# A change to a kernel

A Trainium2 kernel in raw Bass. Each change is traced through the code before it is run; then its result is given, and at the end why.

## The inputs

The reference program's inputs, by name, type and shape:

~~~text
x: float32 [128, 128, 128]
adj: float32 [128, 128, 128]
nodemask: float32 [128, 128]
L0_gnn_W1: float32 [5, 128, 256]
L0_gnn_b1: float32 [5, 256]
L0_gnn_W2: float32 [5, 256, 128]
L0_gnn_b2: float32 [5, 128]
L0_gnn_fusion_w: float32 [5]
L0_ffn_Wg: float32 [8, 128]
L0_ffn_bg: float32 [8]
L0_ffn_W1: float32 [8, 512, 128]
L0_ffn_b1: float32 [8, 512]
L0_ffn_W2: float32 [8, 128, 512]
L0_ffn_b2: float32 [8, 128]
L1_gnn_W: float32 [128, 128]
L1_gnn_b: float32 [128]
L1_ffn_sW1: float32 [128, 128]
L1_ffn_sb1: float32 [128]
L1_ffn_sW2: float32 [128, 128]
L1_ffn_sb2: float32 [128]
L1_ffn_sW3: float32 [128, 128]
L1_ffn_sb3: float32 [128]
L1_ffn_eW1: float32 [4, 128, 128]
L1_ffn_eb1: float32 [4, 128]
L1_ffn_eW2: float32 [4, 128, 64]
L1_ffn_eb2: float32 [4, 64]
L1_ffn_eW3: float32 [4, 64, 128]
L1_ffn_eb3: float32 [4, 128]
L1_ffn_gW: float32 [128, 4]
L1_ffn_gb: float32 [4]
~~~

## The kernel

This version passes the check below. Parts that the changes do not touch are left out, as marked.

~~~python
import numpy as np
import concourse.bass as bass
from concourse import mybir
from contextlib import ExitStack
F32 = mybir.dt.float32
F16 = mybir.dt.float16
F32R = mybir.dt.float32r
I32 = mybir.dt.int32
U16 = mybir.dt.uint16
ALU = mybir.AluOpType
ACT = mybir.ActivationFunctionType
AX = mybir.AxisListType
P = 128
B = 128
N = P
D = P
R = 4
W = R * P
GROUPS = [list(range(25)), [0, 1, 2, 3, 4, 5, 6, 7, 8], [0, 9, 10, 11, 12, 13, 14], [6, 7, 8, 12, 13, 14],
          [3, 4, 5, 9, 10, 11]]
GN = [len(g) for g in GROUPS]
GPT = [P // n for n in GN]
GB = [-(-(-(-B // k)) // R) for k in GPT]
GOFF = [sum(GN[:g]) for g in range(len(GROUPS))]
GR = sum(GN)
NG = max(GN)
NGB = sum(GB)
GHID = 256
E0 = 8
H0 = 512
HC = H0 // P
TILE = 512
NT = (2 * B * N + E0 * (TILE - 1)) // TILE
NTP = NT
# ... lines 35 to 37 left out
NCOL = NTP * R
WW = HC * P + HC * D
# ... lines 40 to 46 stand in the diff
def consts():
    i = np.arange(P)
    ident = np.eye(P, dtype=np.float32)
# ... lines 50 to 54 left out
    before = (i[:, None] < i[None, :]).astype(np.float32)
    b8 = (np.arange(E0)[None, :] < np.arange(E0)[:, None]).astype(np.float32)
    cf = np.concatenate([
# ... lines 58 to 65 stand in the diff
        P * (1.0 - (i[:, None] // E0) % 2).astype(np.float32),
        -((i[:, None] // E0) % 2).astype(np.float32),
# ... lines 68 to 70 left out
        np.broadcast_to(np.arange(P, dtype=np.float32), (P, P)),
        np.broadcast_to(np.arange(NCOL, dtype=np.float32), (P, NCOL)),
    ], axis=1).astype(np.float16)
    selp = np.zeros((2 * R * E1, R, 2, P), np.float32)
    for k in range(R):
# ... lines 76 to 82 stand in the diff
CH_U, CH_1, CH_I, CH_H = 0, P, 2 * P, 3 * P
CH_W = 3 * P + NCOL
def build(nc, x_tok, x_grp, a_grp, w_grp, fus, wg, bg, w_exp, a_t, w_gcn, b_gcn, mask_t,
          w_s, b_s, e_w1, e_w2, e_w3, b_e, b_out, gw, gb, cf_d, ch_d, sel_d, selp_d, out):
    xln_d = nc.dram_tensor("xln_scratch", (B * N, D), F32, kind="Internal").ap()
    y_d = nc.dram_tensor("expert_rows_scratch", (NTP * TILE, D), F32, kind="Internal").ap()
    c_d = [nc.dram_tensor(f"group_rows_scratch{g}", (GB[g] * R * GPT[g] * GN[g], D), F32, kind="Internal").ap()
           for g in range(len(GROUPS))]
    top = ExitStack()
    with top:
        def alloc(ctx, name, shape, dt=F32):
            return ctx.enter_context(nc.sbuf_tensor(name, shape, dt))
        def bank(ctx, name, shape, dt=F32):
            return ctx.enter_context(nc.psum_tensor(name, shape, dt))
        def sem(name):
            return top.enter_context(nc.semaphore(name))
        def pair(name):
            return [sem(name + "_even"), sem(name + "_odd")]
# ... lines 101 to 123 left out
        xtok = alloc(top, "xtok", [P, B, D])
        cf = alloc(top, "cf", [P, CF_W])
        ch = alloc(top, "ch", [P, CH_W], F16)
# ... lines 127 to 161 stand in the diff
        wgt = alloc(early, "wgt", [P, E0])
        bgs = alloc(early, "bgs", [P, E0])
        an = [alloc(early, f"an{p}", [P, 2 * R, N]) for p in range(2)]
# ... lines 165 to 170 stand in the diff
            order = [(0, 0), (1, 0), (2, 0), (3, 0), (4, 0), (0, 1), (0, 2), (1, 1), (0, 3), (2, 1), (0, 4), (3, 1),
                     (4, 1), (0, 5), (1, 2), (0, 6)]
            item = [sum(GB[:g]) + b for g, b in order]
            need = [max(min(t for t, (g, b) in enumerate(order)
                            if g == h and (b + 1) * R * GPT[g] >= min(B, RG * (i + 1)))
# ... lines 176 to 182 stand in the diff
            fw = alloc(ctx, "fw", [P, 5])
# ... lines 184 to 196 left out
            yt = alloc(ctx, "yt", [P, W])
            ht = alloc(ctx, "ht", [P, 2, W])
# ... lines 199 to 205 stand in the diff
            tv = [alloc(ctx, f"tv{k}", [P, RG]) for k in range(3)]
# ... lines 207 to 224 left out
            loaded = pair("g_loaded")
            set_ = sem("g_set")
# ... lines 227 to 240 left out
            y_done = sem("g_y_done")
# ... lines 242 to 244 left out
            h_done = sem("g_h_done")
# ... lines 246 to 248 left out
            o_done = sem("g_o_done")
            os_ready = sem("g_os_ready")
            orl_ready = sem("g_orl_ready")
            rows_stored = pair("g_stored")
            ct_loaded = pair("r_loaded")
            deg_ready = sem("r_deg_ready")
# ... lines 255 to 273 left out
            TURNS = range(NB + 4 + LAG)
            with nc.Block() as block:
                @block.sync
# ... lines 277 to 289 stand in the diff
                            sp.wait_ge(rows_stored[p], 16 * ((t + 2 - p) // 2) + 1)
                        if i >= 2:
                            sp.wait_ge(sel_done, i - 1)
                        for g in range(len(GROUPS)):
                            src = c_d[g][0:B * GN[g], :].rearrange("(b h n) d -> (h n) b d", h=2, n=GN[g])
                            sp.dma_start(ct[i % 2][2 * GOFF[g]:2 * GOFF[g] + 2 * GN[g], :, :],
# ... lines 296 to 302 stand in the diff
                        sp.wait_ge(xl_ready, 2 * i + 2)
                        sp.dma_start(xln_d.rearrange("(b n) d -> n b d", n=N)[:, RG * i:RG * i + RG, :],
                                     xl[i % 2][:, :, :]).then_inc(xln_stored[i % 2], 16)
                    load(0)
                    sp.dma_start(cf[:, CF_ID:CF_ID + P], cf_d[:, CF_ID:CF_ID + P]).then_inc(id_loaded, 16)
                    sp.dma_start(fw[:, :], fus).then_inc(c_loaded, 16)
                    load(1)
                    sp.dma_start(cf[:, CF_ID + P:CF_W], cf_d[:, CF_ID + P:CF_W]).then_inc(rest_loaded, 16)
                    for t in TURNS:
# ... lines 312 to 320 left out
                        if t < NGB:
                            if t >= 2:
                                sp.wait_ge(z_done, t - 1)
                            sp.dma_start(wj[t % 2][:, :], w_grp[item[t]]).then_inc(w_got[t % 2], 16)
# ... lines 325 to 328 left out
                        if 0 <= i + 1 < NB:
                            load_rows(i + 1)
                        if t + 2 < NGB:
# ... lines 332 to 337 stand in the diff
                            sp.dma_start(wgt[:, :], wg).then_inc(rc_loaded, 16)
                            sp.dma_start(bgs[:, :], bg).then_inc(rc_loaded, 16)
                    for p in range(2):
                        sp.wait_ge(xln_stored[p], 8 * NB + 1)
# ... lines 342 to 344 left out
                def _(pool):
                    nc.gpsimd.memset(mhalf[:, :], -0.5).then_inc(half_set, 1)
                    nc.gpsimd.memset(dsum[:, :, :], 0.0).then_inc(deg_ready, 1)
                    pool.wait_ge(half_set, 1)
                    pool.wait_ge(id_loaded, 16)
# ... lines 350 to 358 stand in the diff
                        nc.gpsimd.tensor_tensor(root[j % 2][:, :], pre[j % 2][:, :], mhalf[:, :], ALU.pow)\
# ... lines 360 to 365 left out
                          .then_inc(groot_done, 1)
# ... lines 367 to 375 stand in the diff
                        if 0 <= b - 1 < NB:
# ... lines 377 to 379 left out
                        if t + 1 < NGB:
                            if t + 1 >= 2:
                                pool.wait_ge(xs_ready, t)
# ... lines 383 to 395 stand in the diff
                        act.sem_inc(rows_stored[p], 1)
# ... lines 397 to 399 left out
                    def turned(b, h):
                        act.wait_ge(gt_done, 2 * b + h + 1)
                        nc.scalar.activation(xt[:, h, :], p_gt[h][:, :, :].rearrange("p r d -> p (r d)"), ACT.Copy)\
                          .then_inc(xt_ready, 1)
                    for t in TURNS:
# ... lines 405 to 420 left out
                        if first:
                            act.wait_ge(xsb_ready, t + 1)
                            for k in range(R):
# ... lines 424 to 429 stand in the diff
                            for c in range(2):
                                act.wait_ge(h_done, 2 * t + c - 1)
                                nc.scalar.activation(ht[:, c, :], p_h[c][:, :], ACT.Relu,
                                                     bias=wj[1 - p][:, GHID + 2 * D + c:GHID + 2 * D + c + 1])\
                                  .then_inc(ht_ready, 1)
                        if third:
# ... lines 436 to 443 stand in the diff
                        pe.wait_ge(xl_ready, 2 * b + h + 1)
# ... lines 445 to 449 left out
                    pe.wait_ge(set_, 1)
                    pe.wait_ge(id_loaded, 16)
                    for t in TURNS:
# ... lines 453 to 466 left out
                        if middle:
# ... lines 468 to 473 left out
                            last.then_inc(y_done, 1)
# ... lines 475 to 506 left out
                        if back:
# ... lines 508 to 511 left out
                            last.then_inc(o_done, 1)
                        if third:
                            turn_rows(i - 2, 0)
                        if middle:
                            pe.wait_ge(w_got[q], 16 * ((t - 1) // 2) + 16)
                            pe.wait_ge(yt_ready, t)
                            for c in range(2):
                                nc.tensor.matmul(p_h[c][:, :], wj[q][:, c * P:(c + 1) * P], yt[:, :],
                                                 start=True, stop=True).then_inc(h_done, 1)
# ... lines 521 to 523 left out
                def _(dve):
                    nc.vector.memset(ones[:, :], 1.0).then_inc(set_, 1)
                    dve.sem_inc(os_ready, 1)
                    def fusion():
# ... lines 528 to 530 left out
                        nc.vector.tensor_scalar(fe[:, :], fw[:, :], fm[:, 0:1], None, ALU.subtract).then_inc(fus_s, 1)
# ... lines 532 to 550 left out
                    for t in TURNS:
# ... lines 552 to 558 left out
                        def after(n):
# ... lines 560 to 566 left out
                        if second:
                            if b % (NB // 2) == 0:
                                dve.wait_ge(x_loaded[b // (NB // 2)], 64)
                            dve.wait_ge(sel_done, b + 1)
                            for h in range(2):
                                rows = xtok[0:NG, RG * b:RG * b + RG, :].rearrange("p (b h) d -> p b h d", h=2)[
# ... lines 573 to 575 left out
                        if first:
                            dve.wait_ge(loaded[p], 32 * (t // 2) + 32)
# ... lines 578 to 592 left out
                        if middle:
                            dve.wait_ge(y_done, t)
# ... lines 595 to 600 stand in the diff
                        if search:
# ... lines 602 to 651 left out
                        if search:
# ... lines 653 to 657 left out
                            after(7)
                            step(same(wd[:, :, :], lt, tv[1]))
# ... lines 660 to 665 stand in the diff
                                                                      ALU.mult, ALU.add)
# ... lines 667 to 691 left out
        with ExitStack() as ctx:
# ... lines 693 to 745 left out
            with nc.Block() as block:
                @block.gpsimd
                def _(pool):
                    pool.wait_ge(deg_safe, 1)
# ... lines 750 to 765 stand in the diff
                    zero = ch[:, CH_I:CH_I + 2 * E0].unsqueeze(1).to_broadcast([P, B // 2, 2 * E0])
                    for k in range(2):
                        for h in range(2):
                            last = nc.scalar.activation(mt[:, k, :, 2 * E0 * (1 + h):2 * E0 * (1 + h) + 2 * E0],
                                                        zero, ACT.Copy, scale=0.0)
                    last.then_inc(pad_ready, 1)
                    def distance(m):
                        nc.scalar.activation(gap[m % 2][:, :], ch[:, CH_H:CH_H + NCOL], ACT.Abs,
                                             bias=neg_win[:, m:m + 1]).then_inc(gap_ready, 1)
                    def hot(m):
                        act.wait_ge(gap_ready, m + 1)
                        last = nc.scalar.activation(oh[:, m, :], gap[m % 2][:, :], ACT.Relu, scale=-1.0, bias=1.0)
                        if m + 2 < MB:
                            last.then_inc(gap_used, 1)
                            act.wait_ge(gap_used, m + 1)
                            distance(m + 2)
                    act.wait_ge(win_ready, 1)
                    for m in range(2):
                        distance(m)
                    for m in range(AHEAD):
                        hot(m)
                    for m in range(MB):
                        act.wait_ge(rows_done, m + 1)
                        if m >= 2:
                            act.wait_ge(id_done, m - 1)
                        nc.scalar.activation(rows_[m % 2][:, :], p_rows[m % 2][:, 0:P], ACT.Copy)\
                          .then_inc(rows_ready, 1)
                        if m + AHEAD < MB:
                            hot(m + AHEAD)
                @block.tensor
                def _(pe):
# ... lines 797 to 809 left out
                    half = [slice(h * B // 2, (h + 1) * B // 2) for h in range(2)]
# ... lines 811 to 826 left out
                    for m in range(MB):
                        if m == MB - 1:
                            pe.wait_ge(dis_done, 1)
                            nc.tensor.transpose(p_dis[:, 0:N], dis_g[:, :], ident).then_inc(dis_turned, 1)
# ... lines 831 to 843 left out
                def _(dve):
# ... lines 845 to 849 left out
                    nc.vector.tensor_scalar(deg[:, :], deg[:, :], 1.0, 1e-8, ALU.add, ALU.add).then_inc(deg_safe, 1)
# ... lines 851 to 879 left out
                    nc.vector.tensor_scalar(neg_win[:, :], win_i[:, :], -2.0, cf[:, CF_Q + E0 + 1:CF_Q + E0 + 2],
                                            ALU.mult, ALU.add).then_inc(win_ready, 1)
# ... lines 882 to 923 left out
                    step(nc.vector.tensor_reduce(tex[:, :], tge[:, :, :], AX.X, ALU.add))
                    dve.wait_ge(id_done, MB)
                    step(nc.vector.tensor_copy(idh[:, :], p_id[:, 0:NCOL]))
# ... lines 927 to 932 stand in the diff
            bc = [alloc(ctx, f"bc{p}", [P, EW - WW]) for p in range(2)]
# ... lines 934 to 940 left out
            yo = [alloc(ctx, f"eyo{p}", [P, R, D]) for p in range(2)]
            p_x = bank(ctx, "p_ex", [P, R, D])
            p_h = [bank(ctx, f"p_eh{c}", [P, W]) for c in range(HC)]
            p_y = [bank(ctx, f"p_ey{p}", [P, W]) for p in range(2)]
# ... lines 945 to 952 stand in the diff
            xl_ready = sem("e_xl_ready")
            h_done = sem("e_h_done")
# ... lines 955 to 961 stand in the diff
            yo_ready = sem("e_yo_ready")
            stored = pair("e_stored")
            set_ = sem("e_set")
# ... lines 965 to 977 stand in the diff
                        for k in range(R):
                            pool.indirect_dma_start(
                                out=xg[p][:, k, :], out_offset=None, in_=xln_d,
                                in_offset=bass.IndirectOffsetOnAxis(ap=ids[:, R * j + k:R * j + k + 1], axis=0))\
                                .then_inc(gathered[p], 16)
                    gather(0, 0)
                    gather(1, 1)
                    for j in range(2, NTP):
                        pool.wait_ge(x_done, j - 1)
                        gather(j, j % 2)
                @block.scalar
                def _(act):
                    def evacuate(j, p):
                        act.wait_ge(x_done, j + 1)
                        nc.scalar.activation(xh[p][:, :], p_x[:, :, :].rearrange("p r d -> p (r d)"), ACT.Copy)\
                          .then_inc(xh_ready, 1)
                    def hidden(j, p, c):
                        act.wait_ge(h_done, HC * j + c + 1)
                        act.wait_ge(hl_ready, HC * j + c + 1)
                        nc.scalar.activation(hr[c % 2][:, :], p_h[c][:, :], ACT.Relu, bias=bc[p][:, c:c + 1])\
# ... lines 998 to 1022 stand in the diff
                        pe.wait_ge(gathered[p], half * 16 * R + 16 * R)
# ... lines 1024 to 1026 left out
                    def up(j, p, c):
# ... lines 1028 to 1031 left out
                        nc.tensor.matmul(p_h[c][:, :], wh[p][:, cols1(c)], xl[p][:, :], start=False, stop=True)\
                          .then_inc(h_done, 1)
                    def down(j, p, c):
                        pe.wait_ge(hh_ready, HC * j + c + 1)
                        nc.tensor.matmul(p_y[p][:, :], wh[p][:, cols2(c)], hh[:, c, :], start=c == 0, stop=False)
                        nc.tensor.matmul(p_y[p][:, :], wl[p][:, cols2(c)], hh[:, c, :], start=False, stop=False)
                        pe.wait_ge(hl_ready, HC * j + c + 3)
                        last = nc.tensor.matmul(p_y[p][:, :], wh[p][:, cols2(c)], hl[:, c, :],
                                                start=False, stop=c == HC - 1)
                        if c == HC - 1:
                            last.then_inc(y_done, 1)
                    def transpose_y(j, p):
                        pe.wait_ge(yt_ready, j + 1)
                        if not (isinstance(j, int) and j == 0):
                            pe.wait_ge(yo_ready, j)
                        for k in range(R):
                            last = nc.tensor.transpose(p_yo[:, k, :], yt[p][:, k * P:(k + 1) * P], ident)
                        last.then_inc(yo_done, 1)
# ... lines 1050 to 1056 stand in the diff
                            down(j - 1, q, 2)
                        up(j, p, 1)
                        if before:
                            down(j - 1, q, 3)
# ... lines 1061 to 1067 stand in the diff
                        up(j, p, 3)
                        down(j, p, 1)
# ... lines 1070 to 1076 left out
                @block.vector
                def _(dve):
# ... lines 1079 to 1096 stand in the diff
                                                xh[p][:, :].bitcast(F32), ALU.subtract).then_inc(xl_ready, 1)
                    def h_lo(j, c):
# ... lines 1099 to 1104 stand in the diff
                                                ALU.add).then_inc(yt_ready, 1)
                    def turn(i, p, after, before):
# ... lines 1107 to 1132 stand in the diff
                    dve.wait_ge(set_, 3)
                    nc.vector.tensor_tensor(prob[:, 1, :], dif[:, :], prob[:, 0, :], ALU.mult)
# ... lines 1135 to 1141 stand in the diff
            selp = alloc(ctx, "selp", [2 * R * E1, 2, P], F32R)
            own = alloc(ctx, "own", [2 * R * E1, R])
# ... lines 1144 to 1158 left out
            x4l = alloc(ctx, "x4l", [P, W], F32R)
            w1h = alloc(ctx, "w1h", [P, E1 + 1, P], F32R)
            w1l = alloc(ctx, "w1l", [P, E1 + 1, P], F32R)
            gr = alloc(ctx, "gr", [P, R, D])
            hs = [alloc(ctx, f"hs{k}", [P, W]) for k in range(2)]
            he = [alloc(ctx, f"he{e}", [P, W]) for e in range(E1)]
            rp = [alloc(ctx, f"rp{k}", [P, W]) for k in range(2)]
            rc = [alloc(ctx, f"rc{k}", [P, W]) for k in range(2)]
            cw = alloc(ctx, "cw", [P, R, E1])
            cws = alloc(ctx, "cws", [P, P // (R * E1), R, E1], F32R)
            cwt = alloc(ctx, "cwt", [KV, P], F32R)
# ... lines 1170 to 1179 left out
            set_ = sem("l_set")
# ... lines 1181 to 1213 left out
            h_done = sem("l_h_done")
# ... lines 1215 to 1218 left out
            stored = pair("l_stored")
            SX = 17
            with nc.Block() as block:
                @block.sync
                def _(sp):
                    def load(j, p):
                        sp.dma_start(at[p][:, :, :], a_t[:, bass.ds(R * j, R), :]).then_inc(a_loaded[p], 16)
                    def body(i, p, complete, norm, aggregate, hidden, finish):
                        j = i + p
                        if complete and aggregate:
                            sp.wait_ge(ag_done, j - 1)
                        if complete:
                            load(j, p)
                        if finish:
                            sp.wait_ge(out_ready, j - 2)
                            sp.dma_start(out.rearrange("b n d -> n b d")[:, bass.ds(R * (j - 4), R), :],
                                         outx[p][:, :, :]).then_inc(stored[p], 16)
                    turns5(sp, NB, body)
                    for p in range(2):
                        sp.wait_ge(stored[p], 8 * NB + 1)
                @block.gpsimd
                def _(pool):
                    def rows(j, p, c, ks):
                        for k in ks:
                            pool.indirect_dma_start(
                                out=yg[p][:, c, k, :], out_offset=None, in_=y_d,
                                in_offset=bass.IndirectOffsetOnAxis(ap=pos_i[:, c, R * j + k:R * j + k + 1], axis=0))\
                                .then_inc(gathered[p], 16)
                    def roots(n, k):
                        pool.wait_ge(pre_ready[k], n)
                        nc.gpsimd.tensor_tensor(root[k][:, :], pre[k][:, :], mhalf[:, 0:R], ALU.pow)\
                          .then_inc(root_done[k], 1)
                    def body(i, p, complete, norm, aggregate, hidden, finish):
                        j = i + p
                        q = 1 - p
                        more = complete and not (isinstance(j, int) and j == NB - 1)
                        if more:
                            if norm:
                                pool.wait_ge(x2_ready, 2 * j)
                            pool.sem_inc(passed, 1)
                            rows(j + 1, q, 0, range(R))
                        if complete:
                            roots(j + 1, 0)
                        early = R // 2 if isinstance(j, int) and j <= 2 else R
                        if more:
                            rows(j + 1, q, 1, range(early))
                        if norm:
                            roots(j, 1)
                        if more:
                            rows(j + 1, q, 1, range(early, R))
                    rows(0, 0, 0, range(R))
                    rows(0, 0, 1, range(R))
                    turns5(pool, NB, body)
                @block.scalar
                def _(act):
                    act.sem_inc(stored[0], 1)
                    act.sem_inc(stored[1], 1)
                    act.wait_ge(set_, 2)
                    def relu(c, u, dst, bias):
                        act.wait_ge(h_done, 8 * c + u + 1)
                        nc.scalar.activation(dst, p_h[u % 2][:, :], ACT.Relu, bias=bias).then_inc(h_ready, 1)
# ... lines 1280 to 1287 left out
                    def body(i, p, complete, norm, aggregate, hidden, finish):
# ... lines 1289 to 1293 left out
                        if hidden:
                            act.wait_ge(t4_done, j - 2)
                            nc.scalar.activation(x4t[:, :], flat(p_tb), ACT.Copy).then_inc(x4t_ready, 1)
                            act.wait_ge(x4t_ready, j - 2)
                            nc.scalar.activation(x4h[:, :], x4t[:, :], ACT.Copy).then_inc(x4h_ready, 1)
# ... lines 1299 to 1334 left out
                def _(pe):
# ... lines 1336 to 1340 left out
                    def up(c, e):
                        dst = p_h[e % 2][:, :]
# ... lines 1343 to 1430 left out
                def _(dve):
# ... lines 1432 to 1471 left out
                    def body(i, p, complete, norm, aggregate, hidden, finish):
# ... lines 1473 to 1478 left out
                        def after(n):
# ... lines 1480 to 1637 left out
def layout(x, adj, nodemask, L0_gnn_W1, L0_gnn_b1, L0_gnn_W2, L0_gnn_b2, L0_gnn_fusion_w, L0_ffn_Wg, L0_ffn_bg,
# ... lines 1639 to 1644 left out
    a_grp = np.zeros((NGB, P, R, P), f)
# ... lines 1646 to 1660 left out
    w_exp = np.concatenate([
# ... lines 1662 to 1665 left out
        np.zeros((P, E0, 1), f)], axis=2)
    b_out = np.zeros((KV, R, D), f)
# ... lines 1668 to 1696 left out
~~~

## The check

Each version is built for the chip and then run in the instruction-level simulator with its race detector on. The run must end, and the outputs must be finite and agree with the reference within bounds. A version can fail by a data race, a semaphore race, a deadlock, NaN or inf, wrong values, a read of memory that it has not written, or a refusal by the build. The simulator fills memory that was never written with NaN and refuses most reads of bytes that still belong to an earlier tile.

## Change 1, to the kernel above

~~~diff
--- before.py
+++ after.py
@@ -40,7 +40,7 @@
 EW = WW + HC + 2
 E1 = 4
 KV = 97
-GA = 4
+GA = 5
 GWID = GHID + 2 * D + 2 + D
 BIG = -3.0e38
 CODE = 1024
@@ -58,8 +58,6 @@
         ident,
         np.broadcast_to(np.arange(E0, 0, -1, dtype=np.float32), (P, E0)),
         np.broadcast_to(b8.reshape(1, -1), (P, E0 * E0)),
-        np.broadcast_to(np.arange(P, dtype=np.float32), (P, P)),
-        i[:, None].astype(np.float32),
         np.broadcast_to(np.arange(NTP, dtype=np.float32), (P, NTP)),
         (i[:, None] + P * i[None, :] + CODE).astype(np.uint16).view(np.float16).astype(np.float32),
         TILE * (i[:, None] % E0 == np.arange(E0)[None, :]).astype(np.float32),
@@ -76,7 +74,7 @@
         for e in range(E1):
             selp[k * E1 + e::R * E1, k, e // 2, (e % 2) * 64:(e % 2) * 64 + 64] = 1
     return cf, ch, sel, selp
-CF_ID, CF_PRI, CF_B8, CF_T, CF_P, CF_J = 0, P, P + E0, P + E0 + E0 * E0, 2 * P + E0 + E0 * E0, 2 * P + E0 + E0 * E0 + 1
+CF_ID, CF_PRI, CF_B8, CF_J = 0, P, P + E0, P + E0 + E0 * E0
 CF_C = CF_J + NTP
 CF_Q = CF_C + B
 CF_W = CF_Q + E0 + 2
@@ -127,35 +125,22 @@
         mhalf = alloc(top, "mhalf", [P, 2 * R])
         ident = cf[:, CF_ID:CF_ID + P]
         pos_i = alloc(top, "pos_i", [P, 2, B], I32)
-        prob = alloc(top, "prob", [P, 2, B])
         dis = alloc(top, "dis", [P, B])
         ids = alloc(top, "ids", [P, NCOL], I32)
-        texp = alloc(top, "texp", [P, NTP], I32)
         tex = alloc(top, "tex", [P, NTP])
         dif = alloc(top, "dif", [P, B])
         x_loaded = [sem("x_loaded_first"), sem("x_loaded_second")]
         half_set = sem("half_set")
         passed = sem("passed")
         wall = alloc(top, "wall", [P, E0, EW])
-        wgcn = alloc(top, "wgcn", [P, D])
-        bgcn = alloc(top, "bgcn", [P, D])
-        maskt = alloc(top, "maskt", [P, B])
-        ws = alloc(top, "ws", [P, 3 * P])
-        bs = alloc(top, "bs", [P, 2])
-        w1 = alloc(top, "w1", [P, E1, P])
-        w2 = alloc(top, "w2", [P, E1, P // 2])
-        w3 = alloc(top, "w3", [P, 2, D])
-        be = alloc(top, "be", [P, E1 + 2])
-        vraw = alloc(top, "vraw", [KV, R, D])
-        gws = alloc(top, "gws", [P, E1])
-        gbs = alloc(top, "gbs", [P, E1])
-        selraw = alloc(top, "selraw", [2 * R * E1, R, 2, P])
+        whi = alloc(top, "whi", [P, E0, WW], F32R)
+        wlo = wall[:, :, 0:WW].bitcast(F32R)
         lc_loaded = sem("l_consts_loaded")
         NC = 13
         lgp = top.enter_context(ExitStack())
-        mask = [alloc(lgp, f"mask{k}", [P, B, E0]) for k in range(2)]
+        mask = [alloc(lgp, f"mask{k}", [P, B, E0], F16) for k in range(2)]
         mb = alloc(lgp, "mb", [P, B, E0], F16)
-        dsum = alloc(lgp, "deg_sums", [P, 2 * R, N])
+        dsum = alloc(lgp, "deg_sums", [P, R, N])
         deg = alloc(lgp, "deg", [P, N])
         early = top.enter_context(ExitStack())
         sel = alloc(early, "sel", [2 * GR, 2 * 32])
@@ -165,6 +150,9 @@
         rc_loaded = sem("r_consts_loaded")
         an_loaded = pair("r_an_loaded")
         w_loaded = sem("w_loaded")
+        whi_ready = sem("w_high_ready")
+        wlo_ready = sem("w_low_ready")
+        W0 = 2
         with ExitStack() as ctx:
             RG = 2 * R
             NB = B // RG
@@ -176,7 +164,6 @@
                         for h in range(len(GROUPS))) for i in range(NB)]
             LAG = 8
             xg = [alloc(ctx, f"xg{p}", [P, R, D]) for p in range(2)]
-            ar = [alloc(ctx, f"ar{p}", [P, R, P]) for p in range(2)]
             ag = [alloc(ctx, f"ag{m}", [P, R, P]) for m in range(GA)]
             wj = [alloc(ctx, f"wj{p}", [P, GWID]) for p in range(2)]
             ones = alloc(ctx, "ones", [P, 1])
@@ -199,7 +186,6 @@
             zs = alloc(ctx, "zs", [P, R, D])
             b2w = [alloc(ctx, f"b2w{p}", [P, D]) for p in range(2)]
             os_ = [alloc(ctx, f"os{p}", [P, R, D]) for p in range(2)]
-            orl = [alloc(ctx, f"orl{p}", [P, R, D]) for p in range(2)]
             ct = [alloc(ctx, f"ct{p}", [2 * GR, R, D]) for p in range(2)]
             lt = alloc(ctx, "lt", [P, RG, E0])
             wd = alloc(ctx, "wd", [P, RG, E0])
@@ -277,13 +263,15 @@
                 def _(sp):
                     def load(j):
                         sp.dma_start(xg[j % 2][:, :, :], x_grp[item[j]]).then_inc(loaded[j % 2], 16)
-                        sp.dma_start(ar[j % 2][:, :, :], a_grp[item[j]]).then_inc(loaded[j % 2], 16)
+                        if j >= GA:
+                            sp.wait_ge(o_done, j - GA + 1)
+                        sp.dma_start(ag[j % GA][:, :, :], a_grp[item[j]]).then_inc(loaded[j % 2], 16)
                     def store(j):
                         g, b = order[j]
                         rows = GPT[g] * GN[g]
                         dst = c_d[g][b * R * rows:(b + 1) * R * rows, :].rearrange("(k r) d -> r k d", r=rows)
                         sp.wait_ge(orl_ready, j + 1)
-                        sp.dma_start(dst, orl[j % 2][0:rows, :, :]).then_inc(rows_stored[j % 2], 16)
+                        sp.dma_start(dst, os_[j % 2][0:rows, :, :]).then_inc(rows_stored[j % 2], 16)
                     def load_rows(i):
                         t = need[i]
                         for p in range(2):
@@ -296,7 +284,7 @@
                                          src[:, R * i:R * i + R, :]).then_inc(ct_loaded[i % 2], 16)
                     def load_adjacency(i):
                         if i >= 2:
-                            sp.wait_ge(deg_ready, i)
+                            sp.wait_ge(deg_ready, 2 * i - 1)
                         sp.dma_start(an[i % 2][:, :, :], a_t.rearrange("m b n -> b m n")[:, RG * i:RG * i + RG, :])\
                           .then_inc(an_loaded[i % 2], 16)
                     def store_normalised(i):
@@ -332,6 +320,8 @@
                             sp.wait_ge(xs_ready, t + 1)
                             sp.wait_ge(ag_ready, t + 1)
                             load(t + 2)
+                        if W0 <= t < W0 + E0:
+                            sp.dma_start(wall[:, t - W0, :], w_exp[:, t - W0, :]).then_inc(w_loaded, 16)
                         if t == 1:
                             sp.dma_start(ch[:, :], ch_d).then_inc(ch_loaded, 16)
                             sp.dma_start(sel[:, :], sel_d).then_inc(rc_loaded, 16)
@@ -350,9 +340,7 @@
                     plus = ident.unsqueeze(1).to_broadcast([P, R, P])
                     def add(j):
                         pool.wait_ge(loaded[j % 2], 32 * (j // 2) + 32)
-                        if j >= GA:
-                            pool.wait_ge(o_done, j - GA + 1)
-                        nc.gpsimd.tensor_tensor(ag[j % GA][:, :, :], ar[j % 2][:, :, :], plus, ALU.add)\
+                        nc.gpsimd.tensor_tensor(ag[j % GA][:, :, :], ag[j % GA][:, :, :], plus, ALU.add)\
                           .then_inc(ag_ready, 1)
                     def group_roots(j):
                         pool.wait_ge(pre_ready, j + 1)
@@ -367,9 +355,10 @@
                     def degrees(b):
                         pool.wait_ge(gnb_ready, b + 1)
                         pool.wait_ge(an_loaded[b % 2], 16 * (b // 2) + 16)
-                        pool.wait_ge(deg_ready, b + 1)
-                        nc.gpsimd.tensor_tensor(dsum[:, :, :], dsum[:, :, :], an[b % 2][:, :, :], ALU.add)\
-                          .then_inc(deg_ready, 1)
+                        for h in range(2):
+                            pool.wait_ge(deg_ready, 2 * b + h + 1)
+                            nc.gpsimd.tensor_tensor(dsum[:, :, :], dsum[:, :, :], an[b % 2][:, h * R:h * R + R, :],
+                                                    ALU.add).then_inc(deg_ready, 1)
                     add(0)
                     for t in TURNS:
                         b = t - LAG - 1
@@ -383,13 +372,12 @@
                             add(t + 1)
                         if 0 <= b < NB:
                             roots(b)
-                    for k, m in ((1, 4), (2, 2)):
-                        pool.wait_ge(deg_ready, NB + k)
-                        nc.gpsimd.tensor_tensor(dsum[:, 0:m, :], dsum[:, 0:m, :], dsum[:, m:2 * m, :], ALU.add)\
-                          .then_inc(deg_ready, 1)
-                    pool.wait_ge(deg_ready, NB + 3)
+                    pool.wait_ge(deg_ready, 2 * NB + 1)
+                    nc.gpsimd.tensor_tensor(dsum[:, 0:2, :], dsum[:, 0:2, :], dsum[:, 2:4, :], ALU.add)\
+                      .then_inc(deg_ready, 1)
+                    pool.wait_ge(deg_ready, 2 * NB + 2)
                     nc.gpsimd.tensor_tensor(deg[:, :], dsum[:, 0, :], dsum[:, 1, :], ALU.add).then_inc(deg_ready, 1)
-                    pool.wait_ge(deg_ready, NB + 4)
+                    pool.wait_ge(deg_ready, 2 * NB + 3)
                 @block.scalar
                 def _(act):
                     for p in range(2):
@@ -424,6 +412,10 @@
                                 last = nc.scalar.activation(xs[p][:, k, :], xg[p][:, k, :], ACT.Identity,
                                                             scale=dsc[p][:, k:k + 1], bias=xsb[p][:, k:k + 1])
                             last.then_inc(xs_ready, 1)
+                        if W0 < t <= W0 + E0:
+                            e = t - W0 - 1
+                            act.wait_ge(w_loaded, 16 * e + 16)
+                            nc.scalar.activation(whi[:, e, :], wall[:, e, 0:WW], ACT.Copy).then_inc(whi_ready, 1)
                         if third:
                             turned(b, 0)
                         if middle:
@@ -436,8 +428,7 @@
                             turned(b, 1)
                         if back:
                             act.wait_ge(os_ready, t)
-                            act.wait_ge(rows_stored[p], 16 * (t // 2) - 15)
-                            nc.scalar.activation(orl[p][:, :, :], os_[p][:, :, :], ACT.Relu).then_inc(orl_ready, 1)
+                            nc.scalar.activation(os_[p][:, :, :], os_[p][:, :, :], ACT.Relu).then_inc(orl_ready, 1)
                 @block.tensor
                 def _(pe):
                     def turn_rows(b, h):
@@ -595,6 +586,11 @@
                             nc.vector.tensor_tensor(ys[:, :, :], p_y[:, :, :],
                                                     dinv[(t - 1) % GA][:, :].unsqueeze(2).to_broadcast([P, R, D]),
                                                     ALU.mult).then_inc(ys_ready, 1)
+                        if W0 + 1 < t <= W0 + 1 + E0:
+                            e = t - W0 - 2
+                            dve.wait_ge(whi_ready, e + 1)
+                            nc.vector.tensor_tensor(wlo[:, e, :], wall[:, e, 0:WW], whi[:, e, :].bitcast(F32),
+                                                    ALU.subtract).then_inc(wlo_ready, 1)
                         if second:
                             dve.wait_ge(x1_ready, b + 1)
                             stats((0,))
@@ -660,6 +656,7 @@
                         if back:
                             dve.wait_ge(o_done, t - 1)
                             dve.wait_ge(b2_s, t - 1)
+                            dve.wait_ge(rows_stored[p], 16 * (t // 2) - 15)
                             for k in range(R):
                                 last = nc.vector.scalar_tensor_tensor(os_[p][:, k, :], p_z[:, k, :],
                                                                       wdi[p][:, k:k + 1], b2w[p][:, :],
@@ -750,16 +747,6 @@
                     nc.gpsimd.tensor_tensor(dis_g[:, :], deg[:, :], mhalf[:, 0:1].to_broadcast([P, N]), ALU.pow)\
                       .then_inc(dis_done, 1)
                     pool.wait_ge(dis_done, 1)
-                @block.sync
-                def _(sp):
-                    sp.dma_start(wall[:, :, :], w_exp).then_inc(w_loaded, 16)
-                    for dst, src in ((wgcn[:, :], w_gcn), (bgcn[:, :], b_gcn), (maskt[:, :], mask_t),
-                                     (ws[:, :], w_s), (bs[:, :], b_s), (w1[:, :, :], e_w1), (w2[:, :, :], e_w2),
-                                     (w3[:, :, :], e_w3), (be[:, :], b_e), (vraw[:, :, :], b_out),
-                                     (gws[:, :], gw), (gbs[:, :], gb), (selraw[:, :, :, :], selp_d)):
-                        sp.dma_start(dst, src).then_inc(lc_loaded, 16)
-                    sp.wait_ge(w_loaded, 16)
-                    sp.wait_ge(lc_loaded, 16 * NC)
                 @block.scalar
                 def _(act):
                     nc.scalar.activation(dif[:, :], dif[:, :], ACT.Exp).then_inc(exp_done, 1)
@@ -927,6 +914,21 @@
                     step(nc.vector.tensor_scalar(ids[:, :], idh[:, :].bitcast(U16), float(-CODE), 0.0,
                                                  ALU.add, ALU.max))
         lgp.close()
+        prob = alloc(top, "prob", [P, 2, B])
+        texp = alloc(top, "texp", [P, NTP], I32)
+        wgcn = alloc(top, "wgcn", [P, D])
+        bgcn = alloc(top, "bgcn", [P, D])
+        maskt = alloc(top, "maskt", [P, B])
+        ws = alloc(top, "ws", [P, 3 * P])
+        bs = alloc(top, "bs", [P, 2])
+        w1 = alloc(top, "w1", [P, E1, P])
+        w2 = alloc(top, "w2", [P, E1, P // 2])
+        w3 = alloc(top, "w3", [P, 2, D])
+        be = alloc(top, "be", [P, E1 + 2])
+        vraw = alloc(top, "vraw", [KV, R, D])
+        gws = alloc(top, "gws", [P, E1])
+        gbs = alloc(top, "gbs", [P, E1])
+        selraw = alloc(top, "selraw", [2 * R * E1, R, 2, P])
         with ExitStack() as ctx:
             wh = [alloc(ctx, f"wh{p}", [P, WW], F32R) for p in range(2)]
             wl = [alloc(ctx, f"wl{p}", [P, WW], F32R) for p in range(2)]
@@ -945,8 +947,9 @@
             p_yo = bank(ctx, "p_eyo", [P, R, D])
             cols1 = lambda c: slice(c * P, (c + 1) * P)
             cols2 = lambda c: slice(H0 + c * D, H0 + (c + 1) * D)
-            w1_ready = sem("e_w1_ready")
-            w2_ready = sem("e_w2_ready")
+            bc_ready = sem("e_bias_ready")
+            w1_copied = pair("e_w1_copied")
+            w2_copied = pair("e_w2_copied")
             gathered = pair("e_gathered")
             x_done = sem("e_x_done")
             xh_ready = sem("e_xh_ready")
@@ -955,7 +958,6 @@
             hr_ready = sem("e_hr_ready")
             hh_ready = sem("e_hh_ready")
             hl_ready = sem("e_hl_ready")
-            wh_ready = sem("e_wh_ready")
             y_done = sem("e_y_done")
             yt_ready = sem("e_yt_ready")
             yo_done = sem("e_yo_done")
@@ -965,13 +967,40 @@
             with nc.Block() as block:
                 @block.sync
                 def _(sp):
-                    dst = y_d.rearrange("(t p) d -> p t d", p=P)
+                    rows = y_d.rearrange("(t p) d -> p t d", p=P)
+                    def l_constants():
+                        for dst, src in ((wgcn[:, :], w_gcn), (bgcn[:, :], b_gcn), (maskt[:, :], mask_t),
+                                         (ws[:, :], w_s), (bs[:, :], b_s), (w1[:, :, :], e_w1), (w2[:, :, :], e_w2),
+                                         (w3[:, :, :], e_w3), (be[:, :], b_e), (vraw[:, :, :], b_out),
+                                         (gws[:, :], gw), (gbs[:, :], gb), (selraw[:, :, :, :], selp_d)):
+                            sp.dma_start(dst, src).then_inc(lc_loaded, 16)
+                    def weights(j, e, half, copied):
+                        cols = slice(half * H0, (half + 1) * H0)
+                        for dst, src in ((wh, whi), (wl, wlo)):
+                            sp.dma_start(dst[j % 2][:, cols], src[:, bass.ds(e, 1), cols].rearrange("p a w -> p (a w)"))\
+                              .then_inc(copied[j % 2], 16)
+                    def of_tile(j):
+                        return sp.value_load(texp[0:1, bass.ds(j, 1)], min_val=0, max_val=E0 - 1)
+                    sp.wait_ge(set_, 1)
+                    for j in range(2):
+                        e = of_tile(j)
+                        weights(j, e, 0, w1_copied)
+                        weights(j, e, 1, w2_copied)
                     for j in range(NTP):
                         p = j % 2
+                        if j + 2 < NTP:
+                            e = of_tile(j + 2)
+                            sp.wait_ge(h_done, HC * j + HC)
+                            weights(j + 2, e, 0, w1_copied)
+                            sp.wait_ge(y_done, j + 1)
+                            weights(j + 2, e, 1, w2_copied)
                         sp.wait_ge(yo_ready, j + 1)
-                        sp.dma_start(dst[:, j * R:j * R + R, :], yo[p][:, :, :]).then_inc(stored[p], 16)
+                        sp.dma_start(rows[:, j * R:j * R + R, :], yo[p][:, :, :]).then_inc(stored[p], 16)
+                        if j == 1:
+                            l_constants()
                     for p in range(2):
                         sp.wait_ge(stored[p], 16 * ((NTP + 1 - p) // 2) + 1)
+                    sp.wait_ge(lc_loaded, 16 * NC)
                 @block.gpsimd
                 def _(pool):
                     def gather(j, p):
@@ -998,25 +1027,18 @@
                           .then_inc(hr_ready, 1)
                         act.wait_ge(hr_ready, HC * j + c + 1)
                         nc.scalar.activation(hh[:, c, :], hr[c % 2][:, :], ACT.Copy).then_inc(hh_ready, 1)
-                    def turned(j, i, p):
-                        act.wait_ge(yo_done, j + 1)
-                        act.wait_ge(stored[p], 8 * i + 1)
-                        nc.scalar.activation(yo[p][:, :, :], p_yo[:, :, :], ACT.Copy).then_inc(yo_ready, 1)
-                    def turn(i, p, after, before):
+                    def turn(i, p, after):
                         j = i + p
                         hidden(j, p, 0)
                         hidden(j, p, 1)
                         if after:
                             evacuate(j + 1, 1 - p)
                         hidden(j, p, 2)
-                        if before:
-                            turned(j - 1, i if p else i - 2, 1 - p)
                         hidden(j, p, 3)
                     evacuate(0, 0)
                     for j in range(NTP):
-                        turn(j - j % 2, j % 2, j < NTP - 1, j >= 1)
-                    last = NTP - 1
-                    turned(last, last - last % 2, last % 2)
+                        act.wait_ge(bc_ready, j + 1)
+                        turn(j - j % 2, j % 2, j < NTP - 1)
                 @block.tensor
                 def _(pe):
                     def transpose_x(j, p, half):
@@ -1050,7 +1072,7 @@
                     def turn(i, p, after, before):
                         j = i + p
                         q = 1 - p
-                        pe.wait_ge(w1_ready, j + 1)
+                        pe.wait_ge(w1_copied[p], 32 * (j // 2) + 32)
                         pe.wait_ge(xh_ready, j + 1)
                         up(j, p, 0)
                         if before:
@@ -1061,7 +1083,7 @@
                         if after:
                             transpose_x(j + 1, q, (j + 1) // 2)
                         up(j, p, 2)
-                        pe.wait_ge(w2_ready, j + 1)
+                        pe.wait_ge(w2_copied[p], 32 * (j // 2) + 32)
                         down(j, p, 0)
                         if before:
                             transpose_y(j - 1, q)
@@ -1079,18 +1101,11 @@
                     dve.sem_inc(stored[0], 1)
                     dve.sem_inc(stored[1], 1)
                     dve.sem_inc(hl_ready, 2)
-                    def take(j, p, w, half, ready):
-                        cols = slice(half * H0, (half + 1) * H0)
-                        nc.vector.tensor_copy(wh[p][:, cols], w[:, cols]).then_inc(wh_ready, 1)
-                        dve.wait_ge(wh_ready, 2 * j + half + 1)
-                        nc.vector.tensor_tensor(wl[p][:, cols], w[:, cols], wh[p][:, cols].bitcast(F32),
-                                                ALU.subtract).then_inc(ready, 1)
                     def of_tile(j):
-                        e = dve.value_load(texp[0:1, bass.ds(j, 1)], min_val=0, max_val=E0 - 1)
-                        return wall[:, bass.ds(e, 1), :].rearrange("p a w -> p (a w)")
-                    def take_1(j, p, w):
-                        nc.vector.tensor_copy(bc[p][:, :], w[:, WW:EW])
-                        take(j, p, w, 0, w1_ready)
+                        return dve.value_load(texp[0:1, bass.ds(j, 1)], min_val=0, max_val=E0 - 1)
+                    def biases(p, e):
+                        nc.vector.tensor_copy(bc[p][:, :], wall[:, bass.ds(e, 1), WW:EW]
+                                              .rearrange("p a w -> p (a w)")).then_inc(bc_ready, 1)
                     def x_lo(j, p):
                         dve.wait_ge(xh_ready, j + 1)
                         nc.vector.tensor_tensor(xl[p][:, :], p_x[:, :, :].rearrange("p r d -> p (r d)"),
@@ -1099,6 +1114,10 @@
                         dve.wait_ge(hh_ready, HC * j + c + 1)
                         nc.vector.tensor_tensor(hl[:, c, :], hr[c % 2][:, :], hh[:, c, :].bitcast(F32), ALU.subtract)\
                           .then_inc(hl_ready, 1)
+                    def turned(j, i, p):
+                        dve.wait_ge(yo_done, j + 1)
+                        dve.wait_ge(stored[p], 8 * i + 1)
+                        nc.vector.tensor_copy(yo[p][:, :, :], p_yo[:, :, :]).then_inc(yo_ready, 1)
                     def rows(j, p):
                         dve.wait_ge(y_done, j + 1)
                         nc.vector.tensor_scalar(yt[p][:, :], p_y[p][:, :], bc[p][:, HC:HC + 1], None,
@@ -1107,26 +1126,24 @@
                         j = i + p
                         q = 1 - p
                         if after and before:
-                            w = of_tile(j + 1)
+                            e = of_tile(j + 1)
                         h_lo(j, 0)
                         if before:
                             rows(j - 1, q)
                         if after and before:
                             dve.wait_ge(yt_ready, j)
-                            take_1(j + 1, q, w)
+                            biases(q, e)
                         h_lo(j, 1)
                         if after:
                             x_lo(j + 1, q)
                         h_lo(j, 2)
-                        if after and before:
-                            take(j + 1, q, w, 1, w2_ready)
+                        if before:
+                            turned(j - 1, i if p else i - 2, q)
                         h_lo(j, 3)
                     nc.vector.tensor_scalar(texp[:, :], tex[:, :], float(E0 - 1), None, ALU.min).then_inc(set_, 1)
                     dve.wait_ge(set_, 1)
                     for t in range(2):
-                        w = of_tile(t)
-                        take_1(t, t, w)
-                        take(t, t, w, 1, w2_ready)
+                        biases(t, of_tile(t))
                     nc.vector.tensor_scalar(prob[:, 1, :], dif[:, :], 1.0, None, ALU.add).then_inc(set_, 1)
                     dve.wait_ge(set_, 2)
                     nc.vector.reciprocal(prob[:, 0, :], prob[:, 1, :]).then_inc(set_, 1)
@@ -1135,7 +1152,9 @@
                     x_lo(0, 0)
                     for j in range(NTP):
                         turn(j - j % 2, j % 2, j < NTP - 1, j >= 1)
-                    rows(NTP - 1, (NTP - 1) % 2)
+                    last = NTP - 1
+                    rows(last, last % 2)
+                    turned(last, last - last % 2, last % 2)
         with ExitStack() as ctx:
             NB = B // R
             vout = alloc(ctx, "vout", [KV, R, D], F32R)
~~~

### Trace

**Step 1. The hunks in order.**
- `GA = 5`: ring length of `ag`, and of `dinv[(t - 1) % GA]`.
- `consts` and the `CF_*` offsets lose 129 columns.
- Top: `prob`, `texp` and the layer constants move down; `whi` is new and `wlo` is a view of `wall`.
- `mask` becomes F16. `dsum` halves to `[P, R, N]`.
- New semaphores `whi_ready` and `wlo_ready`. `w_loaded` now counts one DMA per expert.
- `ar` goes: the adjacency lands in `ag` and pool adds in place.
- `orl` goes: Relu is in place in `os_`.
- `deg_ready` counts change.
- Sync loads `wall[:, t - W0, :]` in turns 2 to 9. Scalar fills `whi` and vector fills `wlo`.
- The routing block loses its sync body.
- Experts: sync copies weights into `wh`/`wl` by DMA with `w1_copied` and `w2_copied`. Vector writes `bc` and `yo`.

**Step 2. Constants.** The concatenation is now 128 + 8 + 64, then NTP. `CF_J = P + E0 + E0 * E0` = 200 agrees. NTP = (32768 + 4088)//512 = 71, so CF_C = 271, CF_Q = 399 and CF_W = 409. The printed use `CF_Q + E0 + 1` = 408 is the last column. Any use of `CF_T` or `CF_P` in omitted lines is unseen.

**Step 3. The `ag` ring.** Is slot j%5 overwritten while the aggregation of item j-5 still reads it? `load(5)`, called in turn 3, waits `o_done >= 1`, which is item 0. Vector's `dve.wait_ge(o_done, t - 1)` in turn t consumes item t-2, so item 0 finishes in PE turn 2. In turn 13, `load(15)` waits 11, item 10, PE turn 12. These are earlier turns, so the wait is reachable. Pool's add waits `loaded` at 32*(j//2)+32, both DMAs of the item. The next item of that parity is loaded only after `ag_ready >= t + 1`, which pool gives after its full wait. The parity pair closes the count.

**Step 4. `os_` in place.** Turn 2, p = 0: vector waits `rows_stored[0] >= 1`, met by `act.sem_inc(rows_stored[p], 1)`. Turn 4 waits 17, the store of item 0. Turn 17, p = 1, waits 16*8-15 = 113, which is seven stores of odd items plus one: items 1 to 13. The write for item 15 is therefore ordered behind the store of item 13. Scalar waits `os_ready >= t`, with one initial increment, so item t-2 is present before Relu. Store waits `orl_ready >= j + 1`. The exact turn of `store` is left out, so a cycle through later vector work cannot be excluded, but the scalar wait it replaces had the same value.

**Step 5. Degrees.** The memset gives 1. `degrees(0)` waits 1 and 2, leaving 3. `degrees(15)` waits 31 and 32, leaving 33 = 2*NB+1. The tail waits 33, 34, 35, all given. `load_adjacency(2)` waits 3, which is both halves of `an[0]` consumed. The last, i = 15, waits 29, which is `degrees(13)` complete. Counts and shapes agree.

**Step 6. Loading `wall`.** Does `w_loaded >= 16 * e + 16` prove that expert e has landed?
- Sync turn 2 issues expert 0 on `w_loaded`, turn 3 expert 1, turn 4 expert 2.
- Scalar turn 3 has e = 0: `act.wait_ge(w_loaded, 16 * e + 16)` waits 16 and then reads `wall[:, 0, 0:WW]`.
- Sync in turn 3, before issuing expert 1, waits `xs_ready >= 4`, `ag_ready >= 4` and, inside `load(5)`, `o_done >= 1`.
- Scalar gives the fourth `xs_ready` in its turn 3, on `last.then_inc(xs_ready, 1)`, which stands before the `w_loaded` wait. So `xs_ready >= 4` says nothing about expert 0 having landed.

Neither `ag_ready` nor `o_done` depends on `w_loaded` for that expert. Sync never waits on `w_loaded` itself in the printed lines. Experts 0 and 1 can therefore both be in flight on one semaphore, and the wait for 16 can be met by part of each.

The Trainium skill's "DMA: Bandwidth & Descriptors" says that two DMAs in flight on one semaphore can pass such a wait before the earlier has fully landed, and asks for one semaphore per in-flight slot. The common SP queue does not help, since the same page says completion is not FIFO per issuing engine.

**Step 7. The same place, middle and last trips.** For e = 4, scalar turn 7 waits 80. Sync turn 7 issues expert 5 after `xs_ready >= 8`, again given before that wait. Expert 6, in sync turn 8, needs `xs_ready >= 9` from scalar turn 8, which follows the wait for 80. So exactly two are possibly outstanding. For e = 7, scalar turn 10 waits 128, the total, and this last wait is exact. Waits 16 to 112 are ambiguous. The neighbouring reusable buffers use pairs (`loaded`, `w_got`, `an_loaded`); this stream has none.

**Step 8. The split itself.** `whi[:, e, :]` is written by scalar, then vector waits `whi_ready >= e + 1`, so the in-place subtraction into `wlo`, which lies on `wall` columns 0:WW, follows scalar's read. Input and output coincide element for element. Columns WW:EW stay intact for `bc`. The only weak link is the DMA wait of step 6.

**Step 9. Expert weight copies.** `texp` is written under `set_`, and sync waits `set_ >= 1` before `value_load`. Each half gives 32 on its own pair, the first on `w1_copied[j%2]` and the second on `w2_copied[j%2]`; PE waits 32*(j//2)+32 on each. The copy for j+2 follows `h_done >= 4j+4`, and PE waited on that parity before those matmuls. The second half follows `y_done >= j+1`. So j = 69 (p = 1) waits 32*34+32 = 1120, 35 copies of pairs. Here the parity split makes the count sound.

**Step 10. `bc` and `yo`.** Two initial biases give `bc_ready` 2. Vector turn 1 gives 3 for tile 2, and turn 69 gives 71 for tile 70. Overwriting `bc[q]` follows `yt_ready >= j`. `turned(0, 0, 0)` waits `stored[0] >= 1`, `turned(2, 2, 0)` waits 17. PE's `transpose_y(j - 1, q)` is issued after `down(j, p, 0)`, which of vector's work in that turn needs only `h_lo(j, 0)`, already done by vector. No cycle appears.

**Step 11. Space.** In the expert phase the top tensors sum to 65536 + 1636 + 1336 + 32 + 1024 + 512 + 1136 + 284 + 512 + 32960 + 32768 + 1024 + 284 + 13376 = 152420 bytes. The expert buffers, with omitted shapes inferred from use, are about 57392, giving 209812 against about 212,800. The group phase grows by 5296 bytes (34832 added, 29536 freed), and its total cannot be formed. The layer phase has about 60572 bytes left, also with omitted allocations. A refusal for space remains possible but is not shown.

**Step 12. Weighing.** The `deg_ready`, `os_`, `ag` and copy counts hold. The definite fault is the shared `w_loaded`: from scalar turn 3, a wait for 16 can be met by increments of experts 0 and 1 mixed. The race detector should report it as a semaphore race at the first such wait. Space refusal ranks behind it as merely possible; a data race on `wall` is the same fault under another name. The forecast is a semaphore race.

Verdict before the run: it fails with a semaphore race (chance of passing: 13 in 100).

### Result

The version was refused by the build.

~~~text
ValueError: only gpsimd can initiate dmas that cast (dtypes that differ, or float32r to float32r), but attempted to cast in_=AP(tensor=SBTensorHandle(name='whi', shape=VecI64([128, 8, 1024]), dtype=dt.float32r, base_partition=0, manual_sbuf_range=None, manual_base_name=None, donated_from=None), offset=RuntimeValue(val=BinaryOp(left=RuntimeValue(val=RegisterHandle(name="SP_tmp_load_texp_3901", engine=SP), min_val=0, max_val=7, guaranteed_mod_val=0, out_of_modulus=1), right=RuntimeValue(val=1024, min_val=1024, max_val=1024, guaranteed_mod_val=0, out_of_modulus=1024), op=mult), min_val=0, max_val=7168, guaranteed_mod_val=0, out_of_modulus=1024), ap=[[8192, 128], [1, 512]], const_val=None, runtime_checks=(), dep_tracking_offset=None) to out=AP(tensor=SBTensorHandle(name='wh0', shape=VecI64([128, 1024]), dtype=dt.float32r, base_partition=0, manual_sbuf_range=None, manual_base_name=None, donat
  line 1713, in kernel: build(nc, *args, out)
  line 968, in build: @block.sync
  line 987, in _: weights(j, e, 0, w1_copied)
  line 980, in weights: sp.dma_start(dst[j % 2][:, cols], src[:, bass.ds(e, 1), cols].rearrange("p a w -> p (a w)"))\
~~~

## Trying a fix

The message says that only gpsimd may issue a DMA that casts, and that float32r to float32r counts as one. The call is the first `weights(j, e, 0, w1_copied)`: source `whi`, destination `wh0`, both float32r, 128 partitions of 512 columns, issued from `sp`; the message is cut in its destination. `wl` from `wlo`, a float32r view of `wall`, has the same slip. Scalar and vector have already rounded both parts, so the repair must move the bits unchanged: both sides viewed as `F32`. That keeps the copies on sync, whereas moving them to gpsimd would put them beside its gathers. The build stopped before the simulator, so step 6 stands untested: scalar's wait for 16 can be filled by experts 0 and 1 together. Sync has to see each expert landed before issuing the next.

~~~diff
--- before.py
+++ after.py
@@ -322,4 +322,6 @@
                             load(t + 2)
                         if W0 <= t < W0 + E0:
+                            if t > W0:
+                                sp.wait_ge(w_loaded, 16 * (t - W0))
                             sp.dma_start(wall[:, t - W0, :], w_exp[:, t - W0, :]).then_inc(w_loaded, 16)
                         if t == 1:
@@ -977,6 +979,7 @@
                     def weights(j, e, half, copied):
                         cols = slice(half * H0, (half + 1) * H0)
-                        for dst, src in ((wh, whi), (wl, wlo)):
-                            sp.dma_start(dst[j % 2][:, cols], src[:, bass.ds(e, 1), cols].rearrange("p a w -> p (a w)"))\
+                        for dst, src in ((wh, whi[:, :, :].bitcast(F32)), (wl, wall)):
+                            sp.dma_start(dst[j % 2][:, cols].bitcast(F32),
+                                         src[:, bass.ds(e, 1), cols].rearrange("p a w -> p (a w)"))\
                               .then_inc(copied[j % 2], 16)
                     def of_tile(j):
~~~

All four DMA operands are now float32 with unchanged shapes and bytes, so the cast refusal should go; `cols` ends at `WW`, inside `wall`. The added wait, 16 to 112, covers only DMAs that sync has already issued, so it cannot close a cycle, and it orders each increment after those counted. Left over: a possible rule that float32r matmul operands be written as float32r, a space refusal, and faults in left-out lines. Passing looks more likely than not. Chance of passing: 72 in 100.

The patched version was refused by the build.

~~~text
AssertionError: ran out of SBUF while allocating tensor outx0 (dt.float32[128, 4, 128]); need 2048B, have 416B (base=228928, top=229344)
  line 1716, in kernel: build(nc, *args, out)
  line 1192, in build: outx = [alloc(ctx, f"outx{p}", [P, R, D]) for p in range(2)]
  line 92, in alloc: return ctx.enter_context(nc.sbuf_tensor(name, shape, dt))
~~~

### A second try, on top of the first

The first fault is gone: the copies now build, and a space fault it hid shows in the layer phase. `outx0` needs 2048 bytes and 416 remain; `outx1` needs 2048 more, so at least 3680 are missing. The `top` allocation of `whi`, 8 * 1024 * 4 = 32768 bytes, set it off: the constants moved off `top` return after `lgp.close()`, `cf` gives back only 516, and so 32252 more bytes stand under the layer phase. Yet `wall` and `whi` are read last by the experts. The constants lie above them, so closing them early would likely free nothing usable, and moving the constants below would burden the group phase again. The repair lays `hs`, `he`, `rp` and `rc`, ten rows of 2048 bytes, on disjoint columns of the dead `wall`.

~~~diff
--- before.py
+++ after.py
@@ -1183,8 +1183,8 @@
             w1l = alloc(ctx, "w1l", [P, E1 + 1, P], F32R)
             gr = alloc(ctx, "gr", [P, R, D])
-            hs = [alloc(ctx, f"hs{k}", [P, W]) for k in range(2)]
-            he = [alloc(ctx, f"he{e}", [P, W]) for e in range(E1)]
-            rp = [alloc(ctx, f"rp{k}", [P, W]) for k in range(2)]
-            rc = [alloc(ctx, f"rc{k}", [P, W]) for k in range(2)]
+            hs = [wall[:, k, 0:W] for k in range(2)]
+            he = [wall[:, e, W:2 * W] for e in range(E1)]
+            rp = [wall[:, 2 + k, 0:W] for k in range(2)]
+            rc = [wall[:, 4 + k, 0:W] for k in range(2)]
             cw = alloc(ctx, "cw", [P, R, E1])
             cws = alloc(ctx, "cws", [P, P // (R * E1), R, E1], F32R)
~~~

The patch frees 20480 bytes before `outx0`, so both `outx` tensors fit and 16800 bytes stay for allocations in the left-out lines behind them. The ten views share no byte, keep the shape `[P, W]` and are contiguous in a row; the experts' block ends before they are written. Risks are a left-out use that needs a tensor handle instead of a slice, and any race or wrong value in the parts never yet simulated. Those weigh more than space. Chance of passing: 73 in 100.

The patched version passed the check.

The run confirms that the float32 views build, that the ten rows on `wall` leave enough space, and that the whole passes; the patched version was not run on a chip. The patch cures both refusals and keeps the change. The wait on `w_loaded` was not tested alone. "Sync has to see each expert landed" is too strong: alternating semaphores would also do, and the wait keeps two expert loads from being in flight together.

## Why change 1 failed

Two rules decide the case. The Trainium skill's "DMA: Bandwidth & Descriptors" page ties casting to gpsimd and reads a float32r source as float32, so a float32r destination always casts. Before the change, `take` filled these tiles with vector instructions, to which the rule does not apply.

The second is that a phase must fit above everything that `top` still holds. `top` stays open to the end, so a tensor whose last reader is in the experts' phase still takes space from the layer phase. Before the change, `top` held no `whi`.

On a chip. The build refuses this version, so no program exists and nothing reaches a chip.

The trace in hindsight. Step 9 fell short. It checked semaphore values for the copies and never the operand types on sync, though `whi` and `wh` are both printed as F32R and `sp.dma_start` has no bitcast. Step 12 then called the shared `w_loaded` the definite fault and forecast a semaphore race, but a refusal while building comes before any simulated race.

Steps 6 and 7 have support in the DMA page. No run shows what the checker says of the single semaphore without the added wait: the first two versions never reached the simulator, and the patched version has the wait.

Step 11 did name the layer phase and its 60572 bytes, and the second refusal came there. The allocations of that phase that the kernel and the change's diff print come to 33872 bytes, so the printed lines alone could not settle it. What they did show was that the layer phase carries 32252 more bytes from `top` than before, and that no printed line of that phase reads `wall` or `whi`; step 12 ranked space as merely possible without that difference.

To carry over. When a change fills a float32r tile by DMA, check both operand dtypes against the issuing engine: float32r to float32r counts as a cast, even though the two types are equal, and only gpsimd may issue it. When it adds a tensor to the outermost scope, recount the space of each later phase, also of those that never use it.
